# A change to a kernel

A Trainium2 kernel in raw Bass. Each change is traced through the code before it is run; then its result is given, and at the end why.

## The inputs

From the reference program:

~~~python
kernel_name = 'mk_flamingo_gated_d1_seqx_r2_c97a7b'
~~~

The reference program's inputs, by name, type and shape:

~~~text
x: float32 [8, 224, 512]
ctx_1024: float32 [8, 750, 512]
mask_Bx1xSxS2_ik0: int32 [8, 1, 224, 750]
g_xattn: float32 [1]
g_ffn: float32 [1]
L0_xattn_W_q: float32 [512, 512]
L0_xattn_W_k: float32 [512, 512]
L0_xattn_W_v: float32 [512, 512]
L0_xattn_W_o: float32 [512, 512]
L0_ffn_gate_w: float32 [8, 512]
L0_ffn_w_gate: float32 [8, 2048, 512]
L0_ffn_w_up: float32 [8, 2048, 512]
L0_ffn_w_down: float32 [8, 512, 2048]
~~~

## The kernel

This version passes the check below. Parts that the changes do not touch are left out, as marked.

~~~python
# ... lines 1 to 4 stand in the diff
F32R = mybir.dt.float32r
BF16 = mybir.dt.bfloat16
I32 = mybir.dt.int32
U32 = mybir.dt.uint32
ALU = mybir.AluOpType
ACT = mybir.ActivationFunctionType
AX_X = mybir.AxisListType.X
ds = bass.ds
B, S, D = 8, 224, 512
S2 = 750
H, DK = 16, 32
E, I = 8, 2048
TOPK = S // E * 2
P = 128
DC = D // P
QP, QC = 112, S // 112
KP, KC = 125, S2 // 125
KN = 376
SK = 2 * KN
HG, NG = 4, H // 4
VH = 8
VT = KC // 2
PAIR = 2 * S
SCALE = float(DK) ** -0.5
EPS = 1e-5
MASKED = -(2.0 ** 100)
SLOTS = B * TOPK
RP, RG = 2 * TOPK, B // 2
IC = I // P
UNIT = 2 * DC * P
GU, DU = IC, IC // 2
NU = GU + DU
# ... lines 37 to 42 stand in the diff
C_SEL = C_SIN + S
C_EVEN = C_SEL + RG * E
C_ODD = C_EVEN + 1
C_BASE = C_ODD + 1
C_END = C_BASE + 1
BE = B * E
ROTATE = [(d + DK // 2) % DK for d in range(DK)]
# ... lines 50 to 55 stand in the diff
    xn_rows = nc.dram_tensor("xn_rows", (B * S, D), F32, kind="Internal").ap()
    out_rows = out.rearrange("b s d -> (b s) d")
    with ExitStack() as top:
        def sem(name):
            return top.enter_context(nc.semaphore(name))
        def sb(stack, name, shape, dt=F32):
            return stack.enter_context(nc.sbuf_tensor(name, shape, dt))
        def ps(stack, name, shape, dt=F32):
            return stack.enter_context(nc.psum_tensor(name, shape, dt))
        cst = sb(top, "cst", [P, C_END])
        ident = cst[:, C_ID:C_ID + P]
        cos, sin = cst[:, C_COS:C_COS + S], cst[:, C_SIN:C_SIN + S]
# ... lines 68 to 95 stand in the diff
        wsplit_hi, wsplit_lo, pads_set = sem("wsplit_hi"), sem("wsplit_lo"), sem("pads_set")
        ctx_in = [sem(f"ctx_in{j}") for j in range(2)]
        ctx_hi, ctx_lo = sem("ctx_hi"), [sem(f"ctx_lo{j}") for j in range(2)]
        k_made, v_made = sem("k_made"), [sem(f"v_made{j}") for j in range(2)]
        k_free = [sem(f"k_free{j}") for j in range(2)]
# ... lines 101 to 108 stand in the diff
            return NG * i + NG // 2 * j + g // 2
        def following(i, j):
            return (i, 1) if j == 0 else (i + 1, 0)
        with nc.Block() as block:
# ... lines 113 to 120 stand in the diff
                    sp.dma_start(c_raw[j][:], ctxT[ds(2 * i + j, 1)].rearrange("o p c n -> p (o c) n")).then_inc(ctx_in[j], 16)
                def store_k(i, j, g):
                    hold(klo_done[g % 2], turn(i, j, g) + 1)
                    sp.dma_start(kd[ds(2 * i + j, 1), g].rearrange("o h p n -> p (o h) n"), k_split[g % 2][:].bitcast(F32)).then_inc(k_stored[g % 2], 16)
                def store_v(i, j, k):
                    hold(v_copied, 2 * KC * i + KC * j + VT * k + VT)
                    chunks = slice(VT * k, VT * k + VT)
                    sp.dma_start(vd[ds(2 * i + j, 1)].rearrange("o a p (c n) -> p (o a) c n", c=KC)[:, :, chunks],
                                 v_out[:, :, chunks]).then_inc(v_stored[k], 16)
                def pair(i, last):
                    for j in range(2):
                        if not last:
                            load_ctx(i + 1, j)
                        for g in range(NG):
                            if g == VT - 1:
# ... lines 136 to 141 stand in the diff
                sp.dma_start(wraw[:, 1], wv).then_inc(wv_in, 16)
# ... lines 143 to 157 stand in the diff
                pool.dma_start(cst[:], consts).then_inc(consts_in, 16)
# ... lines 159 to 164 stand in the diff
                    if k == 0:
                        act.wait_ge(wk_in[c], 16)
                    elif c == 0:
                        act.wait_ge(wv_in, 16)
                    nc.scalar.activation(w_hi[:, k, c], wraw[:, k, c], ACT.Copy).then_inc(wsplit_hi, 1)
                def high_ctx(i, j, c):
# ... lines 171 to 175 left out
                    nc.scalar.activation(c_hi[j][:, c, 0:S2], c_raw[j][:, c, :], ACT.Copy).then_inc(ctx_hi, 1)
                def high_k(i, j, g):
                    act.wait_ge(ksum_done, group(i, j, g) + 1)
                    after(act, k_stored[g % 2], 16 * turn(i, j, g))
                    nc.scalar.activation(k_split[g % 2][:, 0], k_cos[g % 2][:], ACT.Copy).then_inc(khi_done, 1)
                def copy_v(i, j, c):
# ... lines 182 to 189 stand in the diff
                            copy_v(i, j, g)
# ... lines 191 to 196 stand in the diff
                    high_w(0, c)
                    high_ctx(0, 0, c)
# ... lines 199 to 201 left out
                nc.scalar.activation(gains[:], graw[:], ACT.Tanh).then_inc(gains_done, 1)
# ... lines 203 to 207 left out
            def _(dve):
# ... lines 209 to 219 left out
                def rotate(i, j, g, between):
                    n, s = group(i, j, g), g % 2
                    raw = k_ps[s][:, :, 0:KN]
# ... lines 223 to 227 left out
                    nc.vector.stream_shuffle(halves(k_rot[s][:]), raw, ROTATE).then_inc(krot_done, 1)
                    nc.vector.tensor_tensor(halves(k_cos[s][:]), raw, halves(cos), ALU.mult).then_inc(k_free[s], 1)
                    dve.wait_ge(krot_done, n + 1)
                    nc.vector.tensor_tensor(k_rot[s][:], k_rot[s][:], sin, ALU.mult).then_inc(ksin_done, 1)
                    between()
# ... lines 233 to 245 stand in the diff
                    low_ctx(0, 0, c)
                for c in range(DC):
# ... lines 248 to 253 stand in the diff
            @block.tensor
            def _(pe):
                pe.wait_ge(pads_set, 2)
                def keys(i, j, g, first):
                    after(pe, k_free[g % 2], turn(i, j, g))
                    w = slice(g * P, g * P + P)
                    for n in range(2):
                        cols = slice(n * KN, n * KN + KN)
                        o = k_ps[g % 2][:, n, 0:KN]
                        for c in range(DC):
                            if first and n == 0:
                                pe.wait_ge(wsplit_lo, c + 1)
                            if g == 0 and n == 0:
                                pe.wait_ge(ctx_lo[j], DC * i + c + 1)
                            nc.tensor.matmul(o, w_hi[:, 0, c, w], c_hi[j][:, c, cols], start=(c == 0), stop=False)
                            nc.tensor.matmul(o, w_hi[:, 0, c, w], c_lo[j][:, c, cols], start=False, stop=False)
# ... lines 270 to 329 stand in the diff
        flags_sb = sb(st, "flags_sb", [QP, 2, 4, QC])
        lg, ex = sb(st, "lg", [QP, QC, E]), sb(st, "ex", [QP, QC, E])
        aff = sb(st, "aff", [QP, QC, B, E])
        lmax, lsum = sb(st, "lmax", [QP, QC]), sb(st, "lsum", [QP, QC])
        aff8 = [sb(st, f"aff8_{j}", [BE, S]) for j in range(2)]
        top_v, top_i = sb(st, "top_v", [BE, TOPK]), sb(st, "top_i", [BE, TOPK], U32)
# ... lines 336 to 359 stand in the diff
        lsub_done, lexp_done, aff_done = sem("lsub_done"), sem("lexp_done"), sem("aff_done")
        x2o_done, rows_stored, out_stored = sem("x2o_done"), sem("rows_stored"), sem("out_stored")
        def tile_of(b, h, pc):
            return NT * b + KC // 2 * h + pc
# ... lines 364 to 372 left out
        def quad_emptied(b, q):
            tiles = [tile_of(b, HG * q, 0) + i for i in range(HG * (KC // 2))]
            last = {emptied(n)[0].name: emptied(n) for n in tiles}
# ... lines 376 to 381 left out
        with nc.Block() as block:
            @block.sync
            def _(sp):
                def hold(s_, v_):
                    if v_ > 0:
                        sp.wait_ge(s_, v_)
                        sp.nop(nofuse=True)
                def load_k(b, h):
                    hold(m_made, NS * b + QC * (h + 2 - KSLOTS))
                    g, k, s = h // HG, h % HG, h % KSLOTS
                    for r, part in ((0, 0), (1, 1), (2, 0)):
                        sp.dma_start(ks[r * WAYS:r * WAYS + WAYS, s:s + 2].bitcast(F32),
                                     kd[ds(b, 1), k:k + 2, part, g * DK:g * DK + DK].rearrange("o g d n -> d (o g) n")).then_inc(ks_in[s // 2], 16)
                def load_v(b, a):
                    hold(pv_done, NG * (b - 1) + VH // HG * (a + 1))
                    sp.dma_start(vs[a][:].rearrange("p c n -> p (c n)"),
                                 vd[ds(b, 1), a].rearrange("o p n -> p (o n)")).then_inc(vs_in[a], 16)
                def load_x(b):
                    hold(xn_done, QC * b)
                    sp.dma_start(x_t[:], x[ds(b, 1)].rearrange("o p c n -> p (o c) n")).then_inc(x_in, 16)
                def load_mq(b):
                    hold(mq_done, b)
                    sp.dma_start(mq_raw[:], maskq[ds(b, 1)].rearrange("o p c n -> p (o c) n")).then_inc(mq_in, 16)
                def load_res(b):
                    hold(rest_free, R_USES * b + 1)
# ... lines 407 to 425 stand in the diff
                            load_x(b + 2)
                        if t == 0 and not first:
                            load_res(b - 1)
                        if t == 2 and not last:
# ... lines 430 to 439 left out
            def _(pool):
                def hold(s_, v_):
                    if v_ > 0:
                        pool.wait_ge(s_, v_)
                        pool.nop(nofuse=True)
                def stack_q(b, g):
                    hold(qlo_done, b + 1)
                    hold(m_made, NS * (b - 1) + QC * (g * HG + HG))
                    for r, part in ((0, q_hi), (1, q_hi), (2, q_lo)):
                        pool.dma_start(qs[r * WAYS:r * WAYS + WAYS, g * HG:g * HG + HG, :].bitcast(F32),
                                     part[g * DK:g * DK + DK].bitcast(F32)).then_inc(qs_in[g], 16)
                def root(b, which, before):
                    hold(mv_done[which], b + 1)
                    hold(rstd_done[which], b)
                    nc.gpsimd.tensor_scalar(var[:, which], mv[:, which, :, 1], EPS, None, ALU.add).then_inc(var_done, 1)
                    hold(var_done, before + 1)
                    nc.gpsimd.tensor_tensor(rstd[:, which], var[:, which], minus_half[:], ALU.pow).then_inc(rstd_done[which], 1)
                def sines(b, n):
                    hold(qrot_done, 2 * b + n + 1)
                    rot = q_rot[:, 2 * n:2 * n + 2]
                    nc.gpsimd.tensor_tensor(rot, rot, sin[:, None, 0:S].broadcast_to((P, 2, S)), ALU.mult).then_inc(qsin_done, 1)
                def spread_parts(b, q):
                    hold(parts_done, NG * b + q + 1)
                    hold(r_made, NG * b + q - 1)
                    nc.gpsimd.tensor_copy(spread[:, q % 2].rearrange("p c (r d) -> p (c r) d", r=HG),
                                          parts[:, q % 2, :, None].broadcast_to((QP, QC * HG, DK))).then_inc(spread_done, 1)
                def store_out(b):
                    hold(x2o_done, QC * b + QC)
                    pool.dma_start(out[ds(b, 1)].rearrange("o (c p) n -> p (o c) n", c=QC), x2o[:]).then_inc(out_stored, 16)
                def store_rows(b):
                    hold(xn2_done, QC * b + QC)
# ... lines 471 to 485 stand in the diff
                            spread_parts(b, t // HG)
                        if not last:
                            if t in (3, 4):
                                sines(b + 1, t - 3)
# ... lines 490 to 513 left out
            def _(act):
# ... lines 515 to 518 left out
                def x_columns(b, n):
                    copy_rows(n, ahead_free, ((ahead_made, F_USES * b + F_XT + n + 1), (rest_free, R_USES * (b - 2) + 1)))
                def x2_columns(b, n):
                    copy_rows(n, rest_free, ((rest_made, R_USES * b + R_XNT + n + 1),))
                def high_q(b):
                    act.wait_ge(qsum_done, b + 1)
                    for g in range(NG):
                        after(act, qs_in[g], 48 * b)
                    nc.scalar.activation(q_hi[:], q_cos[:], ACT.Copy).then_inc(qhi_done, 1)
# ... lines 528 to 534 left out
                def empty(b, h, pc):
# ... lines 536 to 538 left out
                    nc.scalar.activation(e_t[h % (2 * HG)][:, pc], t_ps[tile_of(b, h, pc) % 2][0:KP, 0:PAIR], ACT.Copy).then_inc(t_act, 1)
                def copy_parts(b, q):
                    act.wait_ge(r_made, NG * b + q + 1)
                    nc.scalar.activation(c_r[:], o_ps[:, S:PAIR], ACT.Copy).then_inc(r_copied, 1)
                def logit_exp(b):
# ... lines 544 to 552 stand in the diff
                def body(b, j, first, last):
                    for t in range(H):
                        def next_exp(qc):
                            if t + XLEAD < H:
# ... lines 557 to 586 left out
            def _(dve):
                def hold(s_, v_):
                    if v_ > 0:
                        dve.wait_ge(s_, v_)
                        dve.nop(nofuse=True)
# ... lines 592 to 596 left out
                def moments(b, which, src):
                    for c in range(QC):
                        ins = nc.vector.bn_stats(stats[:, c], src[:, c])
                    done(ins, ahead_step if which == 0 else rest_step, b + 1, alone=True)
                    for c in range(QC):
                        ins = nc.vector.bn_aggr(mv[:, which, c], stats[:, c])
                    ins.then_inc(mv_done[which], 1)
                def norm(b, which, src, dst, s_):
                    dve.wait_ge(rstd_done[which], b + 1)
                    dve.wait_ge(mv_done[which], b + 1)
                    for c in range(QC):
                        nc.vector.tensor_scalar(dst[:, c], src[:, c], mv[:, which, c, 0:1], rstd[:, which, c:c + 1],
                                                ALU.subtract, ALU.mult).then_inc(s_, 1)
                def mask_queries(b):
                    dve.wait_ge(mq_in, 16 * b + 16)
                    for qc in range(QC):
                        after(dve, masked[qc], H * b)
                    nc.vector.tensor_scalar(mq[:, :, 0:S2], mq_raw[:], 0, MASKED, ALU.is_equal, ALU.mult).then_inc(mq_done, 1)
                def mask_scores(b, h, qc):
                    if h == 0:
                        dve.wait_ge(mq_done, b + 1)
                    dve.wait_ge(m_made, NS * b + QC * h + qc + 1)
                    hold(t_made, tile_of(b, h - SR, KC // 2 - 1) + 1)
                    nc.vector.tensor_tensor_reduce(sm[:, h % SR, qc].rearrange("p (a n) -> p a n", a=2), m_ps[qc][0:QP, :, 0:KN],
                                                   mq[:, qc].rearrange("p (a n) -> p a n", a=2), -SCALE, 3e38, ALU.add, ALU.min,
                                                   least[:, h % KSLOTS, qc:qc + 1]).then_inc(masked[qc], 1)
# ... lines 623 to 638 left out
                def turn_q(b, n):
                    rot, turned = q_rot[:, 2 * n:2 * n + 2], q_cos[:, 2 * n:2 * n + 2]
                    raw = w_ps[:, 0:2 * S].rearrange("p (c s) -> p c s", c=2)
                    after(dve, qhi_done, b)
                    after(dve, qlo_done, b)
                    dve.wait_ge(ahead_made, F_USES * b + F_Q + n + 1)
                    dve.nop(nofuse=True)
                    nc.vector.stream_shuffle(rot, raw, ROTATE).then_inc(qrot_done, 1)
                    nc.vector.tensor_tensor(turned, raw, cos[:, None, 0:S].broadcast_to((P, 2, S)), ALU.mult).then_inc(ahead_free, 1)
                def add_q(b):
                    dve.wait_ge(ahead_free, F_USES * b + F_USES)
                    dve.wait_ge(qsin_done, 2 * b + 2)
                    nc.vector.tensor_tensor(q_cos[:], q_cos[:], q_rot[:], ALU.add).then_inc(qsum_done, 1)
                def low_q(b):
                    dve.wait_ge(qhi_done, b + 1)
                    nc.vector.tensor_tensor(q_lo[:], q_cos[:], q_hi[:], ALU.subtract).then_inc(qlo_done, 1)
# ... lines 655 to 692 left out
                def rounds():
# ... lines 694 to 701 left out
                    for k, col in enumerate((C_EVEN, C_ODD)):
                        half = cst[0:BE, col:col + 1]
                        nc.vector.tensor_scalar(gate_all[:, k], top_v[:], half, None, ALU.mult)
                        nc.vector.tensor_scalar(row_all[:, k], top_i[:], cst[0:BE, C_BASE:C_BASE + 1], half, ALU.add, ALU.mult)
# ... lines 706 to 725 stand in the diff
                    moments(b, 0, x_t)
                def next_norm(b):
                    dve.wait_ge(ahead_made, F_USES * b)
                    norm(b, 0, x_t, xn, xn_done)
# ... lines 730 to 793 left out
            def _(pe):
# ... lines 795 to 800 left out
                def turn_x(b, n):
                    if n == 0:
                        pe.wait_ge(rest_free, 1 if b < 2 else R_USES * (b - 2) + 1)
                    else:
                        pe.wait_ge(ahead_free, F_USES * b + F_XT + n)
                    pe.wait_ge(xn_done, QC * (b + 1))
                    turn(xn, n, ahead_made)
# ... lines 808 to 831 left out
                def logits(b):
                    pe.wait_ge(rest_free, R_USES * b + R_LOGIT + 1)
                    for qc in range(QC):
                        for c in range(DC):
                            mm = nc.tensor.matmul(w_ps[0:QP, qc * E:qc * E + E],
# ... lines 837 to 839 left out
                def turn_affinity():
                    pe.wait_ge(rest_free, R_USES * B + 1)
                    pe.wait_ge(aff_done, QC * B)
                    for qc in range(QC):
                        mm = nc.tensor.transpose(w_ps[0:BE, qc * QP:qc * QP + QP], aff[:, qc].rearrange("p b e -> p (b e)"), ident[0:QP, 0:QP])
                    mm.then_inc(rest_made, 1)
                def scores(b, h, qc):
# ... lines 847 to 851 left out
                    for n in range(2):
                        mm = nc.tensor.matmul(m_ps[qc][0:QP, n, 0:KN], qs[:, h, qc * QP:qc * QP + QP],
                                              ks[:, h % KSLOTS, n * KN:n * KN + KN], start=True, stop=True)
                    mm.then_inc(m_made, 1)
                def turn_rows(b, h, pc):
# ... lines 857 to 862 left out
                    for k in range(2):
                        c = 2 * pc + k
                        for qc in range(QC):
                            a = k * S + qc * QP
                            mm = nc.tensor.transpose(t_ps[n % 2][0:KP, a:a + QP], sm[:, h % SR, qc, c * KP:c * KP + KP], ident[0:QP, 0:QP])
                    mm.then_inc(t_made, 1)
                def turn_parts(b, q):
                    after(pe, cx_done, NG * b + q)
                    pe.wait_ge(spread_done, NG * b + q + 1)
                    for qc in range(QC):
                        mm = nc.tensor.transpose(o_ps[:, S + qc * QP:S + qc * QP + QP], spread[:, q % 2, qc], ident[0:QP, 0:QP])
                    mm.then_inc(r_made, 1)
                def values(b, q, part):
                    a, quad = q // 2, q % 2
                    if part == 0:
# ... lines 878 to 880 left out
                        for s_, v_ in quad_emptied(b, q):
                            pe.wait_ge(s_, v_)
                    for c in range(VPART * part, VPART * part + VPART):
                        for r in range(HG):
                            h = HG * q + r
                            v = slice((h % VH) * DK, (h % VH) * DK + DK)
                            mm = nc.tensor.matmul(o_ps[r * WAYS:r * WAYS + WAYS, 0:S], vs[a][:, c, v],
                                                  e_t[h % (2 * HG)][:, c // 2, c % 2 * S:c % 2 * S + S], start=(c == 0), stop=(c == KC - 1))
# ... lines 889 to 900 stand in the diff
                    pe.wait_ge(att_in, 32)
                def body(b, j, first, last):
                    for t in range(H):
# ... lines 904 to 992 left out
                def hold(s_, v_):
                    sp.wait_ge(s_, v_)
                    sp.nop(nofuse=True)
# ... lines 996 to 1007 left out
                def hold(s_, v_):
                    if not (isinstance(v_, int) and v_ <= 0):
                        pool.wait_ge(s_, v_)
                        pool.nop(nofuse=True)
# ... lines 1012 to 1201 left out
    consts = np.zeros((P, C_END), f)
# ... lines 1203 to 1207 left out
    rotations = np.zeros((P, 2, SK), f)
# ... lines 1209 to 1214 left out
    consts[be, C_BASE] = be // E * S
# ... lines 1216 to 1218 left out
    wv = arr(L0_xattn_W_v).reshape(H, DK, D)[turns].reshape(D, D)
    wo = arr(L0_xattn_W_o).T.reshape(H, DK, D)[turns].reshape(NG, HG, DK, D).transpose(1, 2, 0, 3).reshape(P, NG, D)
    ctxT = arr(ctx_1024).transpose(0, 2, 1).reshape(B, DC, P, S2).transpose(0, 2, 1, 3)
    mask = arr(mask_Bx1xSxS2_ik0).reshape(B, S, S2)
    maskq = mask.reshape(B, QC, QP, S2).transpose(0, 2, 1, 3)
# ... lines 1224 to 1242 left out
~~~

## The check

Each version is built for the chip and then run in the instruction-level simulator with its race detector on. The run must end, and the outputs must be finite and agree with the reference within bounds. A version can fail by a data race, a semaphore race, a deadlock, NaN or inf, wrong values, a read of memory that it has not written, or a refusal by the build. The simulator fills memory that was never written with NaN and refuses most reads of bytes that still belong to an earlier tile.

## Change 1, to the kernel above

~~~diff
--- before.py
+++ after.py
@@ -1,4 +1,5 @@
 from contextlib import ExitStack
+from dataclasses import dataclass
 import concourse.bass as bass
 from concourse import mybir
 F32 = mybir.dt.float32
@@ -37,6 +38,9 @@
 NRAW = 4
 LEAD = 3
 WAYS = 32
+KSLOTS = 2 * HG
+VBANKS = 3
+E_OVER = HG + 1
 C_ID = 0
 C_COS = C_ID + P
 C_SIN = C_COS + S
@@ -50,6 +54,52 @@
 def after(eng, sem, value):
     if not (isinstance(value, int) and value <= 0):
         eng.wait_ge(sem, value)
+F_XT, F_Q, F_USES = 0, 2, 4
+@dataclass
+class Both:
+    wraw: object
+    v_out: object
+    k_split: list
+    e_t: list
+    c_raw: list
+    ks: object
+    mq_first: object
+    q_hi: object
+    q_lo: object
+    x_t: object
+    xn: object
+    xT: object
+    q_rot: object
+    q_cos: object
+    qs: object
+    mq: object
+    stats: object
+    mv: object
+    var: object
+    rstd: object
+    minus_half: object
+    wq: object
+    wq_in: object
+    x_in: object
+    mq_in: object
+    mq_done: object
+    fill_set: object
+    ahead_step: object
+    mv_done: list
+    var_done: object
+    rstd_done: list
+    xn_done: object
+    ahead_made: object
+    ahead_free: object
+    qrot_done: object
+    qsin_done: object
+    qsum_done: object
+    qhi_done: object
+    qlo_done: object
+    qs_in: list
+    ks_in: list
+    k_stored: list
+    v_stored: list
 def program(nc, ctxT, x, maskq, wk, wv, wq, wo, gatew, gx, gf, wstream, consts, rotations, out):
     kd = nc.dram_tensor("k_split", (B, NG, 2, P, SK), F32, kind="Internal").ap()
     vd = nc.dram_tensor("v_rows", (B, 2, KP, KC * VH * DK), F32, kind="Internal").ap()
@@ -68,28 +118,56 @@
         gate_all = sb(top, "gate_all", [BE, 2, TOPK])
         row_all = sb(top, "row_all", [BE, 2, TOPK])
         gains = sb(top, "gains", [P, 2])
-        wq_sb, wq_in = sb(top, "wq_sb", [P, DC, D]), sem("wq_in")
-        project_context(nc, sem, sb, ps, ctxT, wk, wv, wq, wq_sb, wq_in, gx, gf, consts, rotations, kd, vd, cst, gains)
-        attend(nc, sem, sb, ps, x, maskq, wq_sb, wq_in, wo, gatew, kd, vd, xn_rows, out, cst, ident,
-               cos, sin, gains, gate_all, row_all)
+        with ExitStack() as mid:
+            with ExitStack() as early:
+                wraw = sb(early, "wraw", [P, 2, DC, D])
+            with ExitStack() as early:
+                v_out = sb(early, "v_out", [KP, 2, KC, VH * DK])
+                k_split = [sb(early, f"k_split{j}", [P, 2, SK], F32R) for j in range(2)]
+            e_t = [sb(mid, f"e_t{j}", [KP, KC // 2, PAIR]) for j in range(E_OVER)]
+            with ExitStack() as early:
+                c_raw = [sb(early, f"c_raw{j}", [P, DC, S2]) for j in range(2)]
+            ks = sb(mid, "ks", [3 * WAYS, KSLOTS, SK], F32R)
+            with ExitStack() as early:
+                mq_first = sb(early, "mq_first", [QP, QC, S2], I32)
+            q_hi, q_lo = sb(mid, "q_hi", [P, NG, S], F32R), sb(mid, "q_lo", [P, NG, S], F32R)
+            both = Both(
+                wraw=wraw, v_out=v_out, k_split=k_split, e_t=e_t, c_raw=c_raw, ks=ks, mq_first=mq_first, q_hi=q_hi, q_lo=q_lo,
+                x_t=sb(mid, "x_t", [QP, QC, D]), xn=sb(mid, "xn", [QP, QC, D]), xT=sb(mid, "xT", [P, 2, 2 * S]),
+                q_rot=sb(mid, "q_rot", [P, NG, S]), q_cos=sb(mid, "q_cos", [P, NG, S]),
+                qs=sb(mid, "qs", [3 * WAYS, H, S], F32R), mq=sb(mid, "mq", [QP, QC, SK]),
+                stats=sb(mid, "stats", [QP, QC, 6]), mv=sb(mid, "mv", [QP, 2, QC, 2]), var=sb(mid, "var", [QP, 2, QC]),
+                rstd=sb(mid, "rstd", [QP, 2, QC]), minus_half=sb(mid, "minus_half", [QP, QC]), wq=sb(mid, "wq_sb", [P, DC, D]),
+                wq_in=sem("wq_in"), x_in=sem("x_in"), mq_in=sem("mq_in"), mq_done=sem("mq_done"), fill_set=sem("fill_set"),
+                ahead_step=sem("ahead_step"), mv_done=[sem(f"mv_done{j}") for j in range(2)], var_done=sem("var_done"),
+                rstd_done=[sem(f"rstd_done{j}") for j in range(2)], xn_done=sem("xn_done"), ahead_made=sem("ahead_made"),
+                ahead_free=sem("ahead_free"), qrot_done=sem("qrot_done"), qsin_done=sem("qsin_done"), qsum_done=sem("qsum_done"),
+                qhi_done=sem("qhi_done"), qlo_done=sem("qlo_done"), qs_in=[sem(f"qs_in{j}") for j in range(NG)],
+                ks_in=[sem(f"ks_in{j}") for j in range(KSLOTS // 2)], k_stored=[sem(f"k_stored{j}") for j in range(2)],
+                v_stored=[sem(f"v_stored{k}") for k in range(KC // VT)])
+            project_context(nc, sem, sb, ps, both, ctxT, wk, wv, wq, x, maskq, gx, gf, consts, rotations, kd, vd, cst, gains)
+            attend(nc, sem, sb, ps, both, x, maskq, wo, gatew, kd, vd, xn_rows, out, cst, ident,
+                   cos, sin, gains, gate_all, row_all)
         experts(nc, sem, sb, ps, wstream, xn_rows, out_rows, cst, ident, gains, gate_all, row_all)
-def project_context(nc, sem, sb, ps, ctxT, wk, wv, wq, wq_sb, wq_in, gx, gf, consts, rotations, kd, vd, cst, gains):
+def project_context(nc, sem, sb, ps, both, ctxT, wk, wv, wq, x, maskq, gx, gf, consts, rotations, kd, vd, cst, gains):
     with ExitStack() as st:
-        wraw = sb(st, "wraw", [P, 2, DC, D])
+        wraw, c_raw, k_split, v_out = both.wraw, both.c_raw, both.k_split, both.v_out
         w_hi = sb(st, "w_hi", [P, 2, DC, D], F32R)
         w_lo = sb(st, "w_lo", [P, 2, DC, D], F32R)
         graw = sb(st, "graw", [P, 2])
         rot = sb(st, "rot", [P, 2, SK])
         cos, sin = rot[:, 0], rot[:, 1]
-        c_raw = [sb(st, f"c_raw{j}", [P, DC, S2]) for j in range(2)]
         c_hi = [sb(st, f"c_hi{j}", [P, DC, SK], F32R) for j in range(2)]
         c_lo = [sb(st, f"c_lo{j}", [P, DC, SK], F32R) for j in range(2)]
         k_cos = [sb(st, f"k_cos{j}", [P, SK]) for j in range(2)]
         k_rot = [sb(st, f"k_rot{j}", [P, SK]) for j in range(2)]
-        k_split = [sb(st, f"k_split{j}", [P, 2, SK], F32R) for j in range(2)]
-        v_out = sb(st, "v_out", [KP, 2, KC, VH * DK])
+        x_t, xn, xT, q_rot, q_cos, q_hi, q_lo, qs, mq = (both.x_t, both.xn, both.xT, both.q_rot, both.q_cos, both.q_hi, both.q_lo,
+                                                         both.qs, both.mq)
+        stats, mv, var, rstd, minus_half, wq_sb = both.stats, both.mv, both.var, both.rstd, both.minus_half, both.wq
+        ident, q_cosines, q_sines = cst[:, C_ID:C_ID + P], cst[:, C_COS:C_COS + S], cst[:, C_SIN:C_SIN + S]
         k_ps = [ps(st, f"k_ps{j}", [P, 2, 512]) for j in range(2)]
-        v_ps = [ps(st, f"v_ps{j}", [P, 512]) for j in range(4)]
+        v_ps = [ps(st, f"v_ps{j}", [P, 512]) for j in range(VBANKS)]
+        q_ps = ps(st, "q_ps", [P, 512])
         wk_in, wv_in = [sem(f"wk_in{c}") for c in range(DC)], sem("wv_in")
         ctx0_in = [sem(f"ctx0_in{c}") for c in range(DC)]
         consts_in, gains_in, gains_done = sem("consts_in"), sem("gains_in"), sem("gains_done")
@@ -101,8 +179,11 @@
         krot_done, ksin_done, ksum_done = sem("krot_done"), sem("ksin_done"), sem("ksum_done")
         khi_done, klo_done = sem("khi_done"), [sem(f"klo_done{j}") for j in range(2)]
         v_copied = sem("v_copied")
-        k_stored = [sem(f"k_stored{j}") for j in range(2)]
-        v_stored = [sem(f"v_stored{k}") for k in range(KC // VT)]
+        k_stored, v_stored = both.k_stored, both.v_stored
+        wq_in, x_in, mq_in, mq_done, fill_set = both.wq_in, both.x_in, both.mq_in, both.mq_done, both.fill_set
+        ahead_step, mv_done, var_done, rstd_done, xn_done = both.ahead_step, both.mv_done, both.var_done, both.rstd_done, both.xn_done
+        ahead_made, ahead_free, qrot_done, qsin_done = both.ahead_made, both.ahead_free, both.qrot_done, both.qsin_done
+        qsum_done, qhi_done, qlo_done, qs_in, ks_in = both.qsum_done, both.qhi_done, both.qlo_done, both.qs_in, both.ks_in
         def group(i, j, g):
             return 2 * NG * i + NG * j + g
         def turn(i, j, g):
@@ -113,8 +194,9 @@
             @block.sync
             def _(sp):
                 def hold(s_, v_):
-                    sp.wait_ge(s_, v_)
-                    sp.nop(nofuse=True)
+                    if not (isinstance(v_, int) and v_ <= 0):
+                        sp.wait_ge(s_, v_)
+                        sp.nop(nofuse=True)
                 def load_ctx(i, j):
                     if not (isinstance(i, int) and i == 0):
                         hold(ctx_lo[j], DC * i)
@@ -136,6 +218,14 @@
                                 store_v(i, j, 0)
                             store_k(i, j, g)
                         store_v(i, j, 1)
+                def load_x(b):
+                    hold(xn_done, QC * b)
+                    sp.dma_start(x_t[:], x[b:b + 1].rearrange("o p c n -> p (o c) n")).then_inc(x_in, 16)
+                def load_k(h):
+                    hold(ctx_lo[h // HG], DC * B // 2)
+                    for r, part in ((0, 0), (1, 1), (2, 0)):
+                        sp.dma_start(both.ks[r * WAYS:r * WAYS + WAYS, h:h + 2].bitcast(F32),
+                                     kd[0:1, h % HG:h % HG + 2, part, h // HG * DK:h // HG * DK + DK].rearrange("o g d n -> d (o g) n")).then_inc(ks_in[h // 2], 16)
                 for c in range(DC):
                     sp.dma_start(wraw[:, 0, c], wk[:, c]).then_inc(wk_in[c], 16)
                     sp.dma_start(c_raw[0][:, c], ctxT[0, :, c]).then_inc(ctx0_in[c], 16)
@@ -143,15 +233,19 @@
                 load_ctx(0, 1)
                 sp.dma_start(graw[:, 0:1], gx).then_inc(gains_in, 16)
                 sp.dma_start(graw[:, 1:2], gf).then_inc(gains_in, 16)
+                load_x(0)
                 pair(0, False)
+                sp.dma_start(wq_sb[:], wq).then_inc(wq_in, 16)
                 with sp.Fori(1, B // 2 - 1) as i:
                     pair(i, False)
-                sp.dma_start(wq_sb[:], wq).then_inc(wq_in, 16)
+                for s in range(2):
+                    hold(k_stored[s], 16 * NG // 2)
+                load_x(1)
+                for h in (0, 2):
+                    load_k(h)
                 pair(B // 2 - 1, True)
-                for s in range(2):
-                    sp.wait_ge(k_stored[s], 16 * B * NG // 2)
-                for k in range(KC // VT):
-                    sp.wait_ge(v_stored[k], 16 * B)
+                for h in (4, 6):
+                    load_k(h)
             @block.gpsimd
             def _(pool):
                 pool.dma_start(rot[:], rotations).then_inc(consts_in, 16)
@@ -159,6 +253,34 @@
                 for j in range(2):
                     nc.gpsimd.memset(c_hi[j][:, :, S2:SK].bitcast(F32), 0.0)
                     nc.gpsimd.memset(c_lo[j][:, :, S2:SK].bitcast(F32), 0.0).then_inc(pads_set, 1)
+                nc.gpsimd.memset(minus_half[:], -0.5).then_inc(fill_set, 1)
+                nc.gpsimd.memset(mq[:, :, S2:SK], MASKED).then_inc(fill_set, 1)
+                def hold(s_, v_):
+                    pool.wait_ge(s_, v_)
+                    pool.nop(nofuse=True)
+                def root(b):
+                    hold(mv_done[0], b + 1)
+                    if b:
+                        hold(rstd_done[0], b)
+                    nc.gpsimd.tensor_scalar(var[:, 0], mv[:, 0, :, 1], EPS, None, ALU.add).then_inc(var_done, 1)
+                    hold(var_done, b + 1)
+                    nc.gpsimd.tensor_tensor(rstd[:, 0], var[:, 0], minus_half[:], ALU.pow).then_inc(rstd_done[0], 1)
+                hold(fill_set, 2)
+                root(0)
+                hold(consts_in, 32)
+                for n in range(2):
+                    hold(qrot_done, n + 1)
+                    half = q_rot[:, 2 * n:2 * n + 2]
+                    nc.gpsimd.tensor_tensor(half, half, q_sines[:, None, 0:S].broadcast_to((P, 2, S)), ALU.mult).then_inc(qsin_done, 1)
+                root(1)
+                hold(qlo_done, 1)
+                for g in range(NG):
+                    for r, part in ((0, q_hi), (1, q_hi), (2, q_lo)):
+                        pool.dma_start(qs[r * WAYS:r * WAYS + WAYS, g * HG:g * HG + HG, :].bitcast(F32),
+                                       part[g * DK:g * DK + DK].bitcast(F32)).then_inc(qs_in[g], 16)
+                for g in range(NG):
+                    hold(qs_in[g], 48)
+                pool.dma_start(both.mq_first[:], maskq[0:1].rearrange("o p c n -> p (o c) n")).then_inc(mq_in, 16)
             @block.scalar
             def _(act):
                 def high_w(k, c):
@@ -182,8 +304,14 @@
                     act.wait_ge(v_made[j], KC * i + c + 1)
                     if c % VT == 0:
                         after(act, v_stored[c // VT], 16 * (2 * i + j))
-                    nc.scalar.activation(v_out[:, :, c], v_ps[(KC * j + c) % 4][0:KP, :].rearrange("p (a n) -> p a n", a=2),
+                    nc.scalar.activation(v_out[:, :, c], v_ps[(KC * j + c) % VBANKS][0:KP, :].rearrange("p (a n) -> p a n", a=2),
                                          ACT.Copy).then_inc(v_copied, 1)
+                def x_columns(n):
+                    act.wait_ge(ahead_made, F_XT + n + 1)
+                    nc.scalar.activation(xT[:, n], q_ps[:, 0:2 * S], ACT.Copy).then_inc(ahead_free, 1)
+                def high_q():
+                    act.wait_ge(qsum_done, 1)
+                    nc.scalar.activation(q_hi[:], q_cos[:], ACT.Copy).then_inc(qhi_done, 1)
                 def pair(i, last):
                     for j in range(2):
                         for g in range(NG):
@@ -191,6 +319,10 @@
                             high_k(i, j, g)
                             if not (last and j):
                                 high_ctx(*following(i, j), g)
+                            if last and j == 0 and g in (0, 1):
+                                x_columns(g)
+                            if last and j == 1 and g == 1:
+                                high_q()
                         for c in range(NG, KC):
                             copy_v(i, j, c)
                 for c in range(DC):
@@ -233,13 +365,60 @@
                     dve.wait_ge(k_free[s], turn(i, j, g) + 1)
                     dve.wait_ge(ksin_done, n + 1)
                     nc.vector.tensor_tensor(k_cos[s][:], k_cos[s][:], k_rot[s][:], ALU.add).then_inc(ksum_done, 1)
+                def moments(b):
+                    dve.wait_ge(x_in, 16 * (b + 1))
+                    if b:
+                        dve.wait_ge(xn_done, QC * b)
+                    for c in range(QC):
+                        ins = nc.vector.bn_stats(stats[:, c], x_t[:, c])
+                    ins.then_inc(ahead_step, 1)
+                    dve.wait_ge(ahead_step, b + 1)
+                    dve.nop(nofuse=True)
+                    for c in range(QC):
+                        ins = nc.vector.bn_aggr(mv[:, 0, c], stats[:, c])
+                    ins.then_inc(mv_done[0], 1)
+                def norm(b):
+                    if b:
+                        dve.wait_ge(ahead_made, F_USES * b)
+                    dve.wait_ge(rstd_done[0], b + 1)
+                    dve.wait_ge(mv_done[0], b + 1)
+                    for c in range(QC):
+                        nc.vector.tensor_scalar(xn[:, c], x_t[:, c], mv[:, 0, c, 0:1], rstd[:, 0, c:c + 1],
+                                                ALU.subtract, ALU.mult).then_inc(xn_done, 1)
+                def turn_q(n):
+                    raw = q_ps[:, 0:2 * S].rearrange("p (c s) -> p c s", c=2)
+                    dve.wait_ge(ahead_made, F_Q + n + 1)
+                    dve.nop(nofuse=True)
+                    nc.vector.stream_shuffle(q_rot[:, 2 * n:2 * n + 2], raw, ROTATE).then_inc(qrot_done, 1)
+                    nc.vector.tensor_tensor(q_cos[:, 2 * n:2 * n + 2], raw, q_cosines[:, None, 0:S].broadcast_to((P, 2, S)),
+                                            ALU.mult).then_inc(ahead_free, 1)
+                def add_q():
+                    dve.wait_ge(ahead_free, F_USES)
+                    dve.wait_ge(qsin_done, 2)
+                    nc.vector.tensor_tensor(q_cos[:], q_cos[:], q_rot[:], ALU.add).then_inc(qsum_done, 1)
+                def low_q():
+                    dve.wait_ge(qhi_done, 1)
+                    nc.vector.tensor_tensor(q_lo[:], q_cos[:], q_hi[:], ALU.subtract).then_inc(qlo_done, 1)
+                def mask_queries():
+                    dve.wait_ge(mq_in, 16)
+                    dve.wait_ge(fill_set, 2)
+                    nc.vector.tensor_scalar(mq[:, :, 0:S2], both.mq_first[:], 0, MASKED, ALU.is_equal, ALU.mult).then_inc(mq_done, 1)
                 def pair(i, last):
                     for j in range(2):
                         for g in range(NG):
                             rotate(i, j, g, lambda: low_k(i, j, g - 1) if g else None)
                             if not (last and j):
                                 low_ctx(*following(i, j), g)
+                            if last and j == 0 and g == 2:
+                                turn_q(0)
+                            if last and j == 1:
+                                (add_q, low_q, lambda: norm(1), lambda: None)[g]()
                         low_k(i, j, NG - 1)
+                        if last and j == 0:
+                            turn_q(1)
+                            moments(1)
+                    if last:
+                        mask_queries()
                 dve.wait_ge(pads_set, 2)
                 for c in range(DC):
                     low_w(0, c)
@@ -248,6 +427,8 @@
                     low_w(1, c)
                 dve.wait_ge(consts_in, 32)
                 pair(0, False)
+                moments(0)
+                norm(0)
                 with dve.Fori(1, B // 2 - 1) as i:
                     pair(i, False)
                 pair(B // 2 - 1, True)
@@ -270,60 +451,78 @@
                             mm = nc.tensor.matmul(o, w_lo[:, 0, c, w], c_hi[j][:, c, cols], start=False, stop=(c == DC - 1))
                     mm.then_inc(k_made, 1)
                 def values(i, j, k):
-                    after(pe, v_copied, 2 * KC * i + KC * j + k - 3)
+                    after(pe, v_copied, 2 * KC * i + KC * j + k + 1 - VBANKS)
                     rows = slice(k * KP, k * KP + KP)
-                    o = v_ps[(KC * j + k) % 4][0:KP, :]
+                    o = v_ps[(KC * j + k) % VBANKS][0:KP, :]
                     for c in range(DC):
                         nc.tensor.matmul(o, c_hi[j][:, c, rows], w_hi[:, 1, c, :], start=(c == 0), stop=False)
                         nc.tensor.matmul(o, c_hi[j][:, c, rows], w_lo[:, 1, c, :], start=False, stop=False)
                         mm = nc.tensor.matmul(o, c_lo[j][:, c, rows], w_hi[:, 1, c, :], start=False, stop=(c == DC - 1))
                     mm.then_inc(v_made[j], 1)
-                def pair(i, first):
+                def turn_x(n):
+                    if n == 0:
+                        pe.wait_ge(xn_done, QC)
+                    else:
+                        pe.wait_ge(ahead_free, F_XT + n)
+                    for c in range(2 * n, 2 * n + 2):
+                        for qc in range(QC):
+                            a = c % 2 * S + qc * QP
+                            mm = nc.tensor.transpose(q_ps[:, a:a + QP], xn[:, qc, c * P:c * P + P], ident[0:QP, 0:QP])
+                    mm.then_inc(ahead_made, 1)
+                def project_q(n):
+                    pe.wait_ge(ahead_free, F_Q + n)
+                    if n == 0:
+                        pe.wait_ge(wq_in, 16)
+                    for g in range(2 * n, 2 * n + 2):
+                        for c in range(DC):
+                            mm = nc.tensor.matmul(q_ps[:, g % 2 * S:g % 2 * S + S], wq_sb[:, c, g * P:g * P + P],
+                                                  xT[:, c // 2, c % 2 * S:c % 2 * S + S], start=(c == 0), stop=(c == DC - 1))
+                    mm.then_inc(ahead_made, 1)
+                def pair(i, first, last):
                     for j in range(2):
                         for g in range(NG):
                             keys(i, j, g, first and j == 0 and g == 0)
                             if first and j == 0 and g == 0:
                                 pe.wait_ge(wsplit_lo, 2 * DC)
                             values(i, j, g)
+                            if last and j == 0:
+                                if g < 2:
+                                    turn_x(g)
+                                else:
+                                    project_q(g - 2)
                         for k in range(NG, KC):
                             values(i, j, k)
-                pair(0, True)
-                with pe.Fori(1, B // 2) as i:
-                    pair(i, False)
+                pair(0, True, False)
+                with pe.Fori(1, B // 2 - 1) as i:
+                    pair(i, False, False)
+                pair(B // 2 - 1, False, True)
 NS = H * QC
 NT = H * KC // 2
-KSLOTS = 2 * HG
 SR = 4
 MLEAD = 3
 VPART = KC // (HG - 1)
 XLEAD = 2
 DVE_TILES = {0: (0, 1, 2), 1: (1,), 2: (1,), 6: (1, 2), 7: (0, 1), 8: (0,), 10: (2,), 11: (1,), 12: (1,), 13: (0,), 14: (0,), 15: (1,)}
 DVE_ALL = sum(len(pcs) for pcs in DVE_TILES.values())
-F_XT, F_Q, F_USES = 0, 2, 4
 R_Y, R_XNT, R_LOGIT, R_USES = 0, 2, 4, 5
 ROUNDS = TOPK // 8
 def head_of(turn):
     return HG * (turn % HG) + turn // HG
-def attend(nc, sem, sb, ps, x, maskq, wq_sb, wq_in, wo, gatew, kd, vd, xn_rows, out, cst, ident,
+def attend(nc, sem, sb, ps, both, x, maskq, wo, gatew, kd, vd, xn_rows, out, cst, ident,
            cos, sin, gains, gate_all, row_all):
     with ExitStack() as st:
         wo_sb = sb(st, "wo_sb", [P, DC, D])
         gw_sb = sb(st, "gw_sb", [P, DC, E])
-        ks = sb(st, "ks", [3 * WAYS, KSLOTS, SK], F32R)
-        qs = sb(st, "qs", [3 * WAYS, H, S], F32R)
+        ks, qs, mq, x_t, xn, xT = both.ks, both.qs, both.mq, both.x_t, both.xn, both.xT
+        q_rot, q_cos, q_hi, q_lo = both.q_rot, both.q_cos, both.q_hi, both.q_lo
+        stats, mv, var, rstd, minus_half, wq_sb = both.stats, both.mv, both.var, both.rstd, both.minus_half, both.wq
         vs = [sb(st, f"vs{j}", [KP, KC, VH * DK]) for j in range(2)]
-        mq_raw, mq = sb(st, "mq_raw", [QP, QC, S2], I32), sb(st, "mq", [QP, QC, SK])
-        x_t, x_res = sb(st, "x_t", [QP, QC, D]), sb(st, "x_res", [QP, QC, D])
-        stats, mv, rstd = sb(st, "stats", [QP, QC, 6]), sb(st, "mv", [QP, 2, QC, 2]), sb(st, "rstd", [QP, 2, QC])
-        var, minus_half = sb(st, "var", [QP, 2, QC]), sb(st, "minus_half", [QP, QC])
-        xn = sb(st, "xn", [QP, QC, D])
-        xT = sb(st, "xT", [P, 2, 2 * S])
-        q_rot, q_cos = sb(st, "q_rot", [P, NG, S]), sb(st, "q_cos", [P, NG, S])
-        q_hi, q_lo = sb(st, "q_hi", [P, NG, S], F32R), sb(st, "q_lo", [P, NG, S], F32R)
+        mq_raw = sb(st, "mq_raw", [QP, QC, S2], I32)
+        x_res = sb(st, "x_res", [QP, QC, D])
         sm = sb(st, "sm", [QP, SR, QC, SK])
         least, sums = sb(st, "least", [QP, KSLOTS, QC]), sb(st, "sums", [QP, 2, QC, HG])
         parts, spread = sb(st, "parts", [QP, 2, QC * HG]), sb(st, "spread", [QP, 2, QC, P])
-        e_t = [sb(st, f"e_t{j}", [KP, KC // 2, PAIR]) for j in range(2 * HG)]
+        e_t = both.e_t + [sb(st, f"e_t{j}", [KP, KC // 2, PAIR]) for j in range(E_OVER, 2 * HG)]
         c_r, cx = sb(st, "c_r", [P, S]), sb(st, "cx", [P, NG, S])
         x2 = x_res
         x2o, xn2 = sb(st, "x2o", [QP, QC, D]), sb(st, "xn2", [QP, QC, D])
@@ -336,24 +535,18 @@
         m_ps = [ps(st, f"m_ps{j}", [P, 2, 512]) for j in range(QC)]
         t_ps = [ps(st, f"t_ps{j}", [P, 512]) for j in range(2)]
         o_ps, w_ps = ps(st, "o_ps", [P, 512]), ps(st, "w_ps", [P, 512])
-        att_in, fill_set = sem("att_in"), sem("fill_set")
-        x_in, mq_in, xres_in = sem("x_in"), sem("mq_in"), sem("xres_in")
-        mq_done = sem("mq_done")
-        ks_in = [sem(f"ks_in{j}") for j in range(KSLOTS // 2)]
-        vs_in = [sem(f"vs_in{j}") for j in range(2)]
-        qs_in = [sem(f"qs_in{j}") for j in range(NG)]
-        ahead_step, rest_step, flag_step = sem("ahead_step"), sem("rest_step"), sem("flag_step")
-        soft_step = sem("soft_step")
-        mv_done = [sem(f"mv_done{j}") for j in range(2)]
-        var_done, rstd_done = sem("var_done"), [sem(f"rstd_done{j}") for j in range(2)]
-        xn_done, xn2_done = sem("xn_done"), sem("xn2_done")
+        k_stored, v_stored = both.k_stored, both.v_stored
+        x_in, mq_in, mq_done = both.x_in, both.mq_in, both.mq_done
+        ahead_step, mv_done, var_done, rstd_done, xn_done = both.ahead_step, both.mv_done, both.var_done, both.rstd_done, both.xn_done
+        ahead_made, ahead_free, qrot_done, qsin_done = both.ahead_made, both.ahead_free, both.qrot_done, both.qsin_done
+        qsum_done, qhi_done, qlo_done, qs_in, ks_in = both.qsum_done, both.qhi_done, both.qlo_done, both.qs_in, both.ks_in
+        att_in, xres_in, vs_in = sem("att_in"), sem("xres_in"), [sem(f"vs_in{j}") for j in range(2)]
+        rest_step, flag_step, soft_step = sem("rest_step"), sem("flag_step"), sem("soft_step")
+        xn2_done = sem("xn2_done")
         m_made, masked = sem("m_made"), [sem(f"masked{j}") for j in range(QC)]
         exp_done = [sem(f"exp_done{j}") for j in range(QC)]
         t_made, t_act, t_dve = sem("t_made"), sem("t_act"), sem("t_dve")
-        ahead_made, ahead_free = sem("ahead_made"), sem("ahead_free")
         rest_made, rest_free = sem("rest_made"), sem("rest_free")
-        qrot_done, qsin_done, qsum_done = sem("qrot_done"), sem("qsin_done"), sem("qsum_done")
-        qhi_done, qlo_done = sem("qhi_done"), sem("qlo_done")
         parts_done, spread_done = sem("parts_done"), sem("spread_done")
         r_made, r_copied = sem("r_made"), sem("r_copied")
         pv_done, cx_done = sem("pv_done"), sem("cx_done")
@@ -407,19 +600,18 @@
                     hold(x2o_done, QC * b)
                     sp.dma_start(x_res[:], x[ds(b, 1)].rearrange("o p c n -> p (o c) n")).then_inc(xres_in, 16)
                 def start():
-                    load_x(0)
-                    load_mq(0)
-                    load_k(0, 0)
-                    load_k(0, 2)
-                    load_k(0, 4)
+                    for k in range(KC // VT):
+                        hold(v_stored[k], 16 * B)
                     load_v(0, 0)
                     sp.dma_start(wo_sb[:], wo).then_inc(att_in, 16)
                     sp.dma_start(gw_sb[:], gatew).then_inc(att_in, 16)
-                    load_x(1)
+                    for k in range(2):
+                        hold(k_stored[k], 16 * B * NG // 2)
                 def body(b, j, first, last):
                     for t in range(0, H, 2):
                         if t + 6 < H:
-                            load_k(b, t + 6)
+                            if not first or t + 6 >= KSLOTS:
+                                load_k(b, t + 6)
                         elif not last:
                             load_k(b + 1, t + 6 - H)
                         if t == 0 and not last:
@@ -471,15 +663,7 @@
                     pool.dma_start(xn_rows.rearrange("(b c p) n -> b p c n", b=B, c=QC)[ds(b, 1)].rearrange("o p c n -> p (o c) n"),
                                    xn2[:]).then_inc(rows_stored, 16)
                 def start():
-                    nc.gpsimd.memset(minus_half[:], -0.5).then_inc(fill_set, 1)
-                    nc.gpsimd.memset(mq[:, :, S2:SK], MASKED).then_inc(fill_set, 1)
-                    hold(fill_set, 2)
-                    root(0, 0, 0)
-                    for n in range(2):
-                        sines(0, n)
-                    for g in range(NG):
-                        stack_q(0, g)
-                    root(1, 0, 1)
+                    pass
                 def body(b, j, first, last):
                     for t in range(H):
                         if t % HG == HG - 1:
@@ -544,9 +728,10 @@
                     act.wait_ge(lsub_done, b + 1)
                     nc.scalar.activation(ex[:], lg[:], ACT.Exp).then_inc(lexp_done, 1)
                 def start():
-                    for n in range(2):
-                        x_columns(0, n)
-                    high_q(0)
+                    for k in range(KC // VT):
+                        act.wait_ge(v_stored[k], 16 * B)
+                    for k in range(2):
+                        act.wait_ge(k_stored[k], 16 * B * NG // 2)
                     for h in range(XLEAD):
                         for qc in range(QC):
                             exp(0, h, qc)
@@ -706,20 +891,13 @@
                 SOFT = 4
                 def start():
                     nc.vector.memset(flags_sb[:], 0.0).then_inc(rest_free, 1)
-                    dve.wait_ge(x_in, 16)
-                    moments(0, 0, x_t)
-                    norm(0, 0, x_t, xn, xn_done)
-                    for n in range(2):
-                        turn_q(0, n)
-                    add_q(0)
-                    low_q(0)
-                    dve.wait_ge(fill_set, 2)
-                    mask_queries(0)
                     for h in range(MLEAD):
                         for qc in range(QC):
                             mask_scores(0, h, qc)
-                    next_moments(1)
-                    next_norm(1)
+                    for k in range(KC // VT):
+                        dve.wait_ge(v_stored[k], 16 * B)
+                    for k in range(2):
+                        dve.wait_ge(k_stored[k], 16 * B * NG // 2)
                 def next_moments(b):
                     dve.wait_ge(x_in, 16 * (b + 1))
                     dve.wait_ge(xn_done, QC * b)
@@ -889,12 +1067,6 @@
                     if part == HG - 2:
                         mm.then_inc(pv_done, 1)
                 def start():
-                    for n in range(2):
-                        turn_x(0, n)
-                    pe.wait_ge(wq_in, 16)
-                    for n in range(2):
-                        for k in range(2):
-                            project_q(0, n, k)
                     for h in range(MLEAD):
                         for qc in range(QC):
                             scores(0, h, qc)
~~~

### Trace

1. Hunks in order.
 - Imports: `dataclass`.
 - Constants: `KSLOTS = 8`, `VBANKS = 3`, `E_OVER = 5`, the `F_*` group moved, and the `Both` record.
 - `program`: a `mid` stack in which several `early` stacks open and close, so later tensors reuse their bytes. `wraw`, `v_out`, `k_split`, `e_t`, `c_raw`, `ks`, `mq_first`, `q_hi` and `q_lo` are touched.
 - `project_context`: `v_ps` goes from 4 to 3 banks and `q_ps` is new.
 - Sync: new `load_x`, `load_k`, the `wq` load moved, and the closing store waits removed.
 - Gpsimd: fills, roots, sines, q stacking and the `mq_first` load.
 - Scalar: `VBANKS`, `x_columns`, `high_q`.
 - Vector: `moments`, `norm`, `turn_q`, `add_q`, `low_q`, `mask_queries`.
 - Tensor: `turn_x`, `project_q`, and the last pair peeled.
 - `attend`: tensors and semaphores come from `both`, and the starts are shortened with store waits added.

2. Overlay map, bytes per partition from the start of `mid`.
 - `wraw` is 2·4·512·4 = 16384, at 0..16384.
 - After it closes, `v_out` is 12288 at 0..12288, and `k_split` 2·6016 at 12288..24320.
 - `e_t` is 5·5376 = 26880, at 0..26880.
 - `c_raw[0]` is 4·750·4 = 12000 at 26880..38880, and `c_raw[1]` at 38880..50880.
 - `ks` is 8 slots of 752·4 = 3008, at 26880..50944.
 - `mq_first` is 6000 at 50944. `q_hi` and `q_lo` take 3584 each from 50944.
 All starts are multiples of 32.

3. Does `v_out` or `k_split` overwrite `wraw` too early? The first `copy_v` waits for `v_made`, and `values` follows `pe.wait_ge(wsplit_lo, 2 * DC)`, so all splits are done. The first `high_k` waits for `ksum_done`. That increment comes from the Vector queue, after every `low_w(1, c)` there. The Trainium skill states that queue is strict FIFO, and the `wraw[:, 1]` readers on Scalar are its own earlier instructions, each with a `wsplit_hi` that `low_w` waits for. This alias holds.

4. Does `e_t` overwrite bytes still being stored? Scalar's new `start` waits for `v_stored[k]` at 16·8 = 128 and `k_stored[k]` at 16·8·4/2 = 256 before `body`. Vector waits for the same values before its body. Both writers are covered. The PSUM count is 4 + 3 + 1 = 8 banks.

5. `ks` over `c_raw`. The writer is `load_k(h)`, filling `ks[..., h:h + 2]` behind `hold(ctx_lo[h // HG], DC * B // 2)`.
 - h = 0: slots 0 and 1, 26880..32896, inside `c_raw[0]`. The hold is `ctx_lo[0]` ≥ 16, meaning all four j = 0 contexts are split. Fine.
 - h = 2: slots 2 and 3, 32896..38912. `c_raw[0]` ends at 38880. The last 32 bytes, columns 744..751 of slot 3, lie at 38880..38912. Those are `c_raw[1][:, 0, 0:8]` on partitions 0..95, and the hold is again on `ctx_lo[0]`.
 The slot stride is four times 752 elements against 4·750 for a context, so the halves do not line up.

6. Is `c_raw[1]` dead at that moment? The queue runs `pair(2, False)` first. Its j = 1 part calls `load_ctx(3, 1)`, which writes `c_raw[1]` behind `ctx_lo[1]` ≥ 12. Next come `k_stored` ≥ 32, `load_x(1)`, `load_k(0)` and `load_k(2)`, and only then `pair(3, True)`. The readers of `c_raw[1]` for i = 3 are `high_ctx(*following(3, 0), g)` and `low_ctx(3, 1, g)`, in the last pair at j = 0. `load_k(2)` waits for neither and does not wait for `ctx_in[1]`. Two DMAs therefore write the same 32 bytes. The Scalar and Vector reads are unordered with the `ks` write.

7. Could padding save it? 12000 = 375·32, so 32-byte padding adds nothing. A 64-byte grain would put `c_raw[1]` at 38912 exactly. The printed lines do not show the grain of `nc.sbuf_tensor`; the SBUF padding described for the higher layer is 32 bytes per partition. The overlap stands under that grain.

8. `load_k(4)` and `load_k(6)` hold `ctx_lo[1]` ≥ 16 and are issued after the last pair. They cover 38912..50944, past the last split, so they are sound. The source `kd[0:1]` is covered by `k_stored` ≥ 32: batch 0 stores two groups per semaphore, and each slot's next store waits for the previous one through `high_k`.

9. `mq_first` over `q_hi` and `q_lo`: the load follows `hold(qs_in[g], 48)` for all four g, so the stacking reads have ended. `low_q` precedes `qlo_done`. `mask_queries` reads behind `mq_in` ≥ 16, and the next `q_hi` write lies in the next block.

10. `values` with three banks: n = 12i + 6j + k needs the copy of n − 3, which is count n − 2. The wait is `... + k + 1 - VBANKS` = n − 2. Since 12 mod 3 = 0, the bank index agrees across trips.

11. Deadlock around `q_ps` in the last pair.
 - `turn_x(0)` needs `xn_done` 2, and `x_columns(0)` gives `ahead_free` 1.
 - `turn_x(1)` follows, then `x_columns(1)` gives 2.
 - `project_q(0)` at g = 2 raises `ahead_made` to 3. `turn_q(0)` after rotate 2 gives `ahead_free` 3.
 - `project_q(1)` raises `ahead_made` to 4, then `turn_q(1)` gives 4.
 - At j = 1 `add_q` needs 4 and two sines. `norm(1)` needs `ahead_made` 4 and `rstd_done[0]` 2, and Gpsimd runs `root(1)` after `moments(1)`.
 No cycle appears. Each reuse of `q_ps` has a wait, so two engines never meet in it.

12. Space in `project_context`: `mid` 105792, `top` about 3392, and own tensors 32768 + 32 + 6016 + 24064 + 24064 + 6016 + 6016 = 98976. The sum is 208160 against about 212,800, so it fits.

13. Counters carried into `attend`: `xn_done` is 4 and `x_in` 32, so `load_x(2)` meets its hold. `ks` slots 0..7 are loaded, and `if not first or t + 6 >= KSLOTS` skips only t = 0. These agree.

14. Weighing. One fault was found: `load_k(2)` overruns `c_raw[0]` by 32 bytes into a `c_raw[1]` that has yet to be read. The missing order exists on every schedule, so the race detector should report it before any wrong value in batch 7 could be compared. The remaining doubt is the allocator's grain. The forecast is a data race.

Verdict before the run: it fails with a data race (chance of passing: 22 in 100).

### Result

The version failed with a data race.

~~~text
RaceCondition: Single-core race (core 0)
READ(c_raw1) without proper synchronization with prior op WRITE(ks) that updates ks_in1 to 16, but this READ only waited on ks_in1 >= 0. The prior op is SDMA packets on HWDGE queue of SP (qSPDynamicHW) engines 0,1,2,3,4,5,6,7,8,9,10,11,12,13,14,15 (#60 on engine 0).
Prior Instruction I-259 :  SP DMACopy out=[dt.float32@ks_set+1504:[[6016, 32], [752, 2], [1, 752]]] in=[dt.float32@k_split_set+385024:[[752, 32], [192512, 2], [1, 752]]] queue=qSPDynamicHW mode=Copy oob_is_err=True cce_op=AluOpType.bypass single_packet=False ant_dge_precooked=True  update:S[ks_in1]+=16
Current Instruction I-590 : ACT Activation wait:S[v_made1]>=18 out=[dt.float32r@c_hi1_set:[[3008, 128], [1, 750]]] in=[dt.float32@c_raw1_set:[[3000, 128], [1, 750]], 0, 1, 0] func=ActivationFunctionType.Copy  update:S[ctx_hi]++1
~~~

## Trying a fix

Steps 5 and 6 found it: `ks_set+1504` with `ks_in1` is `load_k(2)`, slots 2 and 3; the `c_raw1` READ is `high_ctx(3, 1, 0)` in the last pair. A 32-byte gap between contexts aligns `c_raw[1]` with slot 4, ordering reads and `load_ctx(3, 1)` alike.

~~~diff
--- before.py
+++ after.py
@@ -127,5 +127,7 @@
             e_t = [sb(mid, f"e_t{j}", [KP, KC // 2, PAIR]) for j in range(E_OVER)]
             with ExitStack() as early:
-                c_raw = [sb(early, f"c_raw{j}", [P, DC, S2]) for j in range(2)]
+                c_raw = [sb(early, "c_raw0", [P, DC, S2])]
+                c_gap = sb(early, "c_gap", [P, DC * (SK - S2)])
+                c_raw.append(sb(early, "c_raw1", [P, DC, S2]))
             ks = sb(mid, "ks", [3 * WAYS, KSLOTS, SK], F32R)
             with ExitStack() as early:
~~~

`c_gap` is 4·2·4 = 32 bytes, so `c_raw[1]` occupies 38912..50912. Slots 0 to 3 end at 38912 and meet only `c_raw[0]` and the gap. Slots 4 to 7 are loaded behind `ctx_lo[1]`. The peak stays below the end of `ks` at 50944, so the space total is unchanged. No wait changes, so no deadlock is added. The remaining risk is another fault hidden behind this race, in left-out lines or in the handover to `attend`. Chance of passing: 84 in 100.

The patched version stopped with an error in the simulator.

~~~text
RuntimeError: Attempt to update semaphore #102 mq_in but it's being used by a software dma
~~~

### A second try, on top of the first

The run shows that the first fault is gone: `c_raw1` is no longer named, and another fault that it hid now shows. `mq_in` is "being used by a software dma". The change lets `pool.dma_start(both.mq_first[:], ...)` add 16 to it, a descriptor-generating load on the GpSimd queue. In `attend`, `load_mq` adds to the same shared semaphore with `sp.dma_start`. Before the change only `sp` did so. The repair chosen gives `mq_in` one kind of issuer while keeping its count at 16 for batch 0. Issuing the first mask load from `sp`, behind `hold(qs_in[g], 48)`, does both; a separate semaphore would shift later counts. Among the other DMA semaphores in `Both`, `x_in`, `ks_in`, `k_stored`, `v_stored` and `wq_in` stay with `sp`, and `qs_in` stays with `pool`.

~~~diff
--- before.py
+++ after.py
@@ -249,4 +249,7 @@
                 for h in (4, 6):
                     load_k(h)
+                for g in range(NG):
+                    hold(qs_in[g], 48)
+                sp.dma_start(both.mq_first[:], maskq[0:1].rearrange("o p c n -> p (o c) n")).then_inc(mq_in, 16)
             @block.gpsimd
             def _(pool):
@@ -281,7 +284,4 @@
                         pool.dma_start(qs[r * WAYS:r * WAYS + WAYS, g * HG:g * HG + HG, :].bitcast(F32),
                                        part[g * DK:g * DK + DK].bitcast(F32)).then_inc(qs_in[g], 16)
-                for g in range(NG):
-                    hold(qs_in[g], 48)
-                pool.dma_start(both.mq_first[:], maskq[0:1].rearrange("o p c n -> p (o c) n")).then_inc(mq_in, 16)
             @block.scalar
             def _(act):
~~~

Both loads on `mq_in` now come from `sp`, and `mask_queries` still sees 16 for batch 0. The four holds keep `mq_first` behind the reads of `q_hi` and `q_lo`. They follow the last pair's stores, none of which needs `mask_queries`, and the stacking needs only `qlo_done`, so no cycle forms. Space is untouched. The remaining risk is a further fault in the handover to `attend`, which the stop may have hidden. Chance of passing: 83 in 100.

The patched version passed the check.

The pass bears out the 32-byte gap and the single issuer of `mq_in`, though the patched version was not run on a chip. The patches cure both faults and keep the change. The first mask load now queues behind the last pair's stores and key loads. Other places: `load_k(2)` in the last pair behind both `ctx_lo`, or an own semaphore for the first mask load, with the later counts of `mq_in` lowered by 16. Naming `high_ctx(3, 1, 0)` leans partly on left-out waits.

## Why change 1 failed

Where two SBUF tensors share bytes, an access of those bytes through the one needs an order with each access of them through the other, unless both only read; waiting for the readers of `c_raw[0]` says nothing of the last reads of `c_raw[1]`. The rule comes from the code's byte map and the first message. Before the change, `ks` was allocated in `attend` and loaded there, after the block that used `c_raw` had ended.

The second rule comes from the simulator's stop: it refuses an update of another kind to a semaphore in use by a software DMA. The message names no instruction; that the update was `load_mq` follows from the printed code, and nothing printed shows what a chip would do there. Before the change, `load_mq` on `sp` raised `mq_in`, and Pool did not.

For the race, a chip would be exposed: `load_k(2)` waits for none of the last pair's reads of `c_raw[1]`. If the `ks` write lands after the context load but before the splits read it, batch 7's context is corrupt (not run).

The trace in hindsight. The forecast was right, by the real cause. Steps 5 and 6 decided it.

One sentence of step 5 is worded wrongly: the slot stride is 752 elements, and it is four slots that come to 4·752 against 4·750 for a context. Its byte ranges are right.

Step 7 left the allocator's grain open; the first result settles that the two tensors share bytes. Step 3 leans on left-out lines for where Scalar splits `wraw[:, 1]`, and step 6 on the left-out body of `low_ctx`.

Steps 9 and 13 checked order and counts around the mask load and the handover, but not which queues raise `mq_in`. The first try's run stopped there, so the change held a second fault that the race had hidden. The patched version raises `mq_in` from `sp` in both blocks.

To carry over. When a tensor is laid over two others and guarded half by half, compare the byte boundaries of both layouts: a padded row (752 against 750) moves the split, and the straddling slot needs an order with the accesses of both tensors, or a gap that restores the boundary. When a load moves to another queue, check also who else raises its semaphore.
